# A change to a kernel

A Trainium2 kernel in raw Bass. Each change is traced through the code before it is run; then its result is given, and at the end why.

## The inputs

From the reference program:

~~~python
kernel_name = 'mk_adaln_d2_jaxref_r4_621a87'
~~~

The reference program's inputs, by name, type and shape:

~~~text
L0_attn_x: float32 [4, 1024, 256]
L0_attn_W_in: float32 [256, 1024]
L0_attn_conv_w: float32 [512, 4]
L0_attn_conv_b: float32 [512]
L0_attn_W_x: float32 [512, 33]
L0_attn_dt_w: float32 [512]
L0_attn_dt_b: float32 [512]
L0_attn_A_log: float32 [512, 16]
L0_attn_D: float32 [512]
L0_attn_W_out: float32 [512, 256]
L0_ffn_Wr: float32 [256, 8]
L0_ffn_W1: float32 [8, 256, 384]
L0_ffn_W2: float32 [8, 384, 256]
L0_ffn_W3: float32 [8, 256, 384]
L0_c: float32 [4, 256]
L0_wmod: float32 [256, 1536]
L1_attn_Wqkv: float32 [3072, 256]
L1_attn_Wo: float32 [256, 1024]
L1_ffn_gate_w: float32 [16, 256]
L1_ffn_w1: float32 [16, 256, 512]
L1_ffn_w2: float32 [16, 512, 256]
L1_c: float32 [4, 256]
L1_wmod: float32 [256, 1536]
~~~

## The kernel

This version passes the check below. Parts that the changes do not touch are left out, as marked.

~~~python
from contextlib import ExitStack
import numpy as np
import concourse.bass as bass
from concourse import mybir
ALU = mybir.AluOpType
ACT = mybir.ActivationFunctionType
F32 = mybir.dt.float32
U32, I32 = mybir.dt.uint32, mybir.dt.int32
AX_X = mybir.AxisListType.X
P = 128
B, T, E = 4, 1024, 256
TILES = B * T // P
TPB = T // P
KE = E // P
EPS_LN = 1e-5
DI, NS, DC = 512, 16, 4
MD = DI // P
CH = 512
CPB = T // CH
CT = CH // P
G = 2
NG = NS // G
STEPS = NS * MD
RING_B = 2
# ... lines 25 to 74 left out
def norm_rows(nc, dve, sh, half, rows, half_ready, row_ready, rows_freed):
    ring = rows.shape[1]
    with dve.Fori(0, B) as b:
# ... lines 78 to 82 left out
        def second_half(j):
# ... lines 84 to 86 left out
            nc.vector.scalar_tensor_tensor(out=rows[:, j % ring, :], in0=half[:, j % 4, :], scalar=sh.rstd[:, bass.ds(tile, 1)],
# ... lines 88 to 93 left out
def phase_mamba(nc, d, sh):
    with ExitStack() as ctx:
        sb = lambda name, shape: ctx.enter_context(nc.sbuf_tensor(name, shape, F32))
        ps = lambda name, shape: ctx.enter_context(nc.psum_tensor(name, shape, F32))
        sem = ctx.enter_context(Semaphores(nc, "ss_"))
        CHUNKS, HALVES, GH = B * CPB, MD // 2, NS // 2
# ... lines 100 to 106 stand in the diff
        WIDE = tuple(g for g in range(GH) if g not in TURNED)
        NT, NW = len(TURNED), len(WIDE)
        RING_DA, RING_DBX, RING_H, RING_B, RING_C = 4, 3, 6, 2, 3
# ... lines 110 to 123 left out
        state = sb("state", [P, STEPS])
        d_diag = sb("d_diag", [P, MD, P])
        xn = sb("xn", [P, CT, E])
        c_t, c_act = sb("c_t", [P, 2, KE, B]), sb("c_act", [P, 2, KE, B])
        mod_t, mod_a = sb("mod_t", [P, 2, KE, 6, B]), sb("mod_a", [P, KE, 2, B])
        taps = sh.mods[:, 0:2].rearrange("p k b e -> p (k b e)").rearrange("p (m j q) -> p m j q", m=MD, j=DC)
        a_log, off = sb("a_log", [P, MD, NS]), sb("off", [P, TILES])
        y_ps = [ps(f"y_ps{i}", [P, CH]) for i in range(2)]
        da_ps = [ps(f"da_ps{i}", [P, CH]) for i in range(RING_DA)]
# ... lines 133 to 140 stand in the diff
        PE_BACK, PE_CONV, ACT_CONV, ACT_BACK = (15, 18, 32, 39), (3, 11, 14, 16), (13, 22, 25, 29), (26, 29, 43, 46)
        ACT_Y, ACT_OUT, ACT_Z, ACT_MAIN, ACT_SILU = 3, (35, 39), (6, 12), (9, 17, 20, 26), 32
        ACT_RAW, ACT_SOFT, ACT_BC, ACT_NEXT, ACT_XN, ACT_TURN = (42, 43, 44, 45), 50, 40, (52, 55), (36, 39, 53, 55), (58, 59)
        DVE_OUT, DVE_RSTD, ACT_KEEP = (47, 50), 31, 6
        PE_LEAD, PE_UT, ACT_UT, ACT_DIAG = 8, (1, 5, 17, 25), (7, 12, 31, 34), (4, 12)
        POOL_W, POOL_GATE, POOL_DELTA, POOL_U, POOL_OWN = 7, (7, 13), 14, 15, 2
# ... lines 147 to 153 stand in the diff
        c_loaded = [sem(f"c_loaded{i}") for i in range(RING_C)]
        x_in = [sem(f"x_in{i}") for i in range(6)]
        wmod_in, small_in, main_in, z_in = [sem("wmod_in0"), sem("wmod_in1")], sem("small_in"), sem("main_in"), sem("z_in")
        block = ctx.enter_context(nc.Block())
        half_of = lambda s: s // HS
        group_of = lambda s: s % HS // GS
        is_own = lambda s: group_of(s) in OWN
        m_of = lambda s: half_of(s) * 2 + s % 2
        gate_of = lambda c, hf: gate[:, 0:2] if hf == 0 else gate[:, 2 + c % 2 * 2:4 + c % 2 * 2]
# ... lines 163 to 168 left out
        def scans_to(c, s):
            return c * STEPS + s + 1
        def groups_to(c, hf, g):
            return c * GC + hf * GH + g + 1
        def wide_to(c, hf, g):
            return (c * HALVES + hf) * NW + WIDE.index(g) + 1
        def turned_at(c, s):
            return ((c * HALVES + half_of(s)) * NT + TURNED.index(group_of(s))) * GS + s % GS
        def ut_at(c, hf, par):
            return (c * HALVES + hf) * 2 + par + 1
        def hc_at(c, s):
            return ((c * HALVES + half_of(s)) * NV + OTHER.index(group_of(s))) * GS + s % GS
# ... lines 181 to 185 left out
        def _(sp):
# ... lines 187 to 198 left out
            def load_b_t(c):
# ... lines 200 to 202 left out
                for j in range(CT):
                    for i, g in enumerate(TURNED):
                        rows = d["bc_rows"][c, 2 * g:2 * g + 2, j * P:(j + 1) * P].rearrange("n p -> p n")
                        sp.dma_start(b_t[:, c % 2, j, 2 * i:2 * i + 2], rows, allow_slow_non_contiguous=True).then_inc(S["b_t_in"], 16)
            def load_c(c, hf, g):
                at = groups_to(c, hf, g) - 1
                if at >= RING_C:
# ... lines 210 to 213 left out
                    else:
                        sp.wait_ge(S["hc_ready"], hc_at(bc, bh * HS + bg * GS + GS - 1) + 1)
# ... lines 216 to 226 left out
            def store_x(c):
                sp.wait_ge(S["out_added"], (c + 1) * 2)
                rows = d["sums0"][c * CH:(c + 1) * CH, :].rearrange("(j p) e -> p j e", p=P)
                sp.dma_start(rows, sh.x[:, c * CT:(c + 1) * CT]).then_inc(sh.x_stored, 16)
            def load_w(b):
                sp.wait_ge(S["out_done"], b * CPB * 2)
                sp.dma_start(sh.w_out[:], d["L0_attn_W_out"].rearrange("(k p) f -> p k f", p=P)).then_inc(S["w_loaded"], 16)
            xt = token_tiles(d["L0_attn_x"])
            w_in = d["L0_attn_W_in"].rearrange("(k p) f -> p k f", p=P)
            sp.dma_start(c_t[:], d["cT"]).then_inc(S["c_in"], 16)
# ... lines 237 to 244 left out
            sp.dma_start(a_log[:], d["L0_attn_A_log"].rearrange("(m p) n -> p m n", p=P)).then_inc(S["a_in"], 16)
            sp.dma_start(sh.x[:, CT:TPB], xt[:, CT:TPB]).then_inc(x_in[1], 16)
            sp.dma_start(wmod[1], d["L1_wmod"].rearrange("(k p) f -> p k f", p=P)).then_inc(wmod_in[1], 16)
            for b in range(1, B):
                sp.dma_start(sh.x[:, b * TPB:(b + 1) * TPB], xt[:, b * TPB:(b + 1) * TPB]).then_inc(x_in[1 + b], 16)
            sp.dma_start(sh.w_out[:], d["L0_attn_W_out"].rearrange("(k p) f -> p k f", p=P)).then_inc(S["w_loaded"], 16)
# ... lines 251 to 257 left out
            sp.wait_ge(S["mod_copied"], 1)
            sp.dma_start(d["mod_rows"].rearrange("l j b e -> (j b) l e"), mod_rows).then_inc(S["mod_stored"], 16)
            for c in range(CHUNKS):
                for i in range(GC):
# ... lines 262 to 271 left out
                    if c == 0 and i == 2:
                        sp.wait_ge(S["mod_stored"], 16)
                        sp.dma_start(sh.mods[:, 2], d["mod_rows"][0, 2].partition_broadcast(P)).then_inc(S["g_in"], 16)
                        sp.wait_ge(S["zeros_set"], 1)
                        for rows in (d["slots1"][FILL1 * P * CHUNKS:], d["out"][B * T:], d["sums0"][B * T:], d["more0"][B * T:]):
                            sp.dma_start(rows.rearrange("(a p) e -> p a e", p=P), zeros_over(rows.shape[0] // P, rows.shape[1])).then_inc(S["filled"], 16)
                    if i + 1 == GC and c + 1 < CHUNKS:
# ... lines 279 to 287 left out
                    if i == 8 and c == CHUNKS - 1:
                        sp.wait_ge(S["conv_summed"], (CHUNKS - 1) * MD)
                        sp.wait_ge(S["w_ready"], B)
                        load_mods(sp, d, sh, 0, 1, sh.route_mods_in)
            sp.wait_ge(S["filled"], 16 * ((FILL1 // 2 + CT // 2) * CHUNKS + 4))
            store_x(CHUNKS - 1)
        @block.tensor
        def _(pe):
            def mod_product(l, a, b):
                if a == 0:
                    pe.wait_ge(wmod_in[l], 16)
# ... lines 299 to 308 stand in the diff
                    for k in range(KE):
                        mm = nc.tensor.transpose(rows_ps[:, l, k * P:(k + 1) * P], mod_t[:, l, k].rearrange("p j b -> p (j b)"), sh.ident[:])
                mm.then_inc(S["turned_mod"], 1)
            def bank_free(c, use):
# ... lines 313 to 315 left out
                elif use in ("main0", "main1"):
# ... lines 317 to 320 left out
                elif use in ("main2", "main3", "bc", "delta"):
# ... lines 322 to 324 left out
                    elif user < 2:
                        pe.wait_ge(S["conv_done"], (c - 1) * MD + user + 1)
                    elif c == 1:
# ... lines 328 to 330 left out
                elif use in ("back0", "back1"):
                    par = int(use[4])
                    if c + 1 < CHUNKS:
# ... lines 334 to 336 left out
                elif use in ("back2", "back3"):
# ... lines 338 to 341 left out
                    else:
                        pe.wait_ge(S["y_copied"], c * MD + int(use[4]) - 1)
                elif use in ("early0", "early1"):
                    pe.wait_ge(S["z_copied"], c * MD + int(use[5]) + 3)
                elif use in ("late0", "late1"):
                    if c:
                        pe.wait_ge(S["y_copied"], (c - 1) * MD + int(use[4]) + 3)
                    else:
                        pe.wait_ge(S["conv_done"], int(use[4]) + 3)
                elif use in ("z0", "z1"):
                    par = int(use[1])
                    if c:
                        pe.wait_ge(S["y_copied"], (c - 1) * MD + par + 1)
# ... lines 355 to 363 left out
            def turn(c, j):
# ... lines 365 to 369 left out
                for k in range(KE):
                    mm = nc.tensor.transpose(proj_ps[k][:, j * P:(j + 1) * P], xn[:, n % CT, k * P:(k + 1) * P], sh.ident[:])
                mm.then_inc(S["xn_turned"], 1)
            def project(c, m):
# ... lines 374 to 380 left out
                for k in range(KE):
                    mm = nc.tensor.matmul(proj_ps[m % 2][:], sh.w_in[:, k, m * P:(m + 1) * P], h_in[:, c % 2, k, :],
                                          start=(k == 0), stop=(k == KE - 1))
                mm.then_inc(S["main_done" if m < MD else "z_done"], 1)
            def convolve(c, m):
# ... lines 386 to 388 left out
                for j in range(DC - 1):
                    mm = nc.tensor.matmul(proj_ps[m % 2][:], taps[:, m, j, :], x_main[:, m % 2, j:j + CH], start=False, stop=(j == DC - 2),
                                          skip_group_check=True)
                mm.then_inc(S["conv_summed"], 1)
            def turn_back(c, m):
                bank_free(c, f"back{m}")
                pe.wait_ge(S["y_taken"], c * MD + m + 1)
                bank = proj_ps[m % 2]
                for j in range(CT):
                    mm = nc.tensor.transpose(bank[:, j * P:(j + 1) * P], u[:, c % 2, m, j * P:(j + 1) * P], sh.ident[:])
                mm.then_inc(S["y_turned"], 1)
            def turn_u(c, hf, par):
                bank_free(c, f"{('early', 'late')[hf]}{par}")
                pe.wait_ge(S["u_ready"], c + 2 if c else hf + 1)
                for j in range(2):
                    for m in range(2):
                        at = slice((2 * par + j) * P, (2 * par + j + 1) * P)
                        mm = nc.tensor.transpose(proj_ps[par][:, (2 * j + m) * P:(2 * j + m + 1) * P], u[:, c % 2, 2 * hf + m, at], sh.ident[:])
                mm.then_inc(S["u_turned"], 1)
            def turned_product(c, s):
# ... lines 409 to 412 left out
                at = c * STEPS + s - RING_DA
                bc, bs = at // STEPS, at % STEPS
# ... lines 415 to 420 left out
                for j in range(CT):
                    mm = nc.tensor.matmul(da_ps[s % RING_DA][:, j * P:(j + 1) * P], u_t[:, j, i % 2, :],
                                          b_diag[:, TURNED.index(group_of(s)) * 2 + i // 2, j, :], start=(j == 0), stop=(j == CT - 1), skip_group_check=True)
                mm.then_inc(S["turned_ready"], 1)
            def bc_product(c):
                bank_free(c, "bc")
                for k in range(MD):
                    if c == 0:
                        pe.wait_ge(S["conv_act"], k + 1)
                    elif k == 0:
                        pe.wait_ge(S["conv_act"], c + MD)
                    mm = nc.tensor.matmul(proj_ps[0][0:1 + 2 * NS, :], sh.w_x[:, k, :], x_conv[:, place_of(c, k), :],
                                          start=(k == 0), stop=(k == MD - 1))
                mm.then_inc(S["bc_done"], 1)
            def delta_product(c):
                bank_free(c, "delta")
                if c == 0:
                    pe.wait_ge(S["one_set"], 1)
# ... lines 439 to 446 stand in the diff
                if first and halves:
                    pe.wait_ge(S["y_taken"], (halves - 1) * 2 + par + 1)
                if first:
                    for j in range(CT):
                        at = slice(j * P, (j + 1) * P)
                        nc.tensor.matmul(y_ps[par][:, at], x_conv[:, place_of(c, hf * 2 + par), at], d_diag[:, hf * 2 + par, :], start=(j == 0), stop=False)
# ... lines 453 to 456 left out
                else:
                    at = hc_at(c, hf * HS + g * GS + i)
                    pe.wait_ge(S["hc_ready"], at + 1)
                    source, done = hc[:, at % RING_H, :], S["summed"]
                for j in range(CT):
                    at = slice(j * P, (j + 1) * P)
                    mm = nc.tensor.matmul(y_ps[par][:, at], source[:, at], sh.ident[:], start=False, stop=(last and j == CT - 1), is_transpose=True)
                mm.then_inc(done, 1)
            def out_product(c, pair):
                pe.wait_ge(S["y_gated"], (c + 1) * HALVES)
                pe.wait_ge(S["w_ready"], c // CPB + 1)
                bank_free(c, f"out{pair}")
                for i in range(2):
                    j = pair * 2 + i
                    for k in range(MD):
                        nc.tensor.matmul(proj_ps[pair][:, i * E:(i + 1) * E], u[:, c % 2, k, j * P:(j + 1) * P], sh.w_out[:, k, :],
                                         start=(k == 0), stop=False)
                    mm = nc.tensor.matmul(proj_ps[pair][:, i * E:(i + 1) * E], sh.ident[:], sh.x[:, c * CT + j, :], start=False, stop=True)
                mm.then_inc(S["out_done"], 1)
            LAST = CHUNKS - 1
            def last_first_blocks(j):
                pair, i = j // 2, j % 2
                if i == 0:
                    pe.wait_ge(S["hc_ready"], hc_at(LAST, STEPS - RING_DA + pair) + 1)
                    pe.wait_ge(S["y_gated"], LAST * HALVES + 1)
                    pe.wait_ge(S["w_ready"], B)
                out = da_ps[pair][:, i * E:(i + 1) * E]
                nc.tensor.matmul(out, sh.ident[:], sh.x[:, LAST * CT + j, :], start=(i == 0), stop=False, skip_group_check=True)
# ... lines 485 to 505 stand in the diff
            project(0, MD)
            mod_product(1, 2, 6)
            turn_mod()
            project(0, MD + 1)
            for j in range(CT):
                turn(1, j)
            pe.wait_ge(S["diag_set"], MD)
            for c in range(CHUNKS):
                for k in range(STEPS):
# ... lines 515 to 522 stand in the diff
                        turn_u(c, 0, PE_UT.index(k))
                    if c + 1 < CHUNKS:
                        if k in PE_MAIN:
                            project(c + 1, PE_MAIN.index(k))
# ... lines 527 to 534 left out
                    if c + 1 < CHUNKS:
# ... lines 536 to 540 left out
                        turn_back(c, PE_BACK.index(k) - 2)
                    if c + 1 < CHUNKS:
                        if k in PE_NEXT:
# ... lines 544 to 553 stand in the diff
        def _(act):
            def deviation(n):
                at = slice(*NORM_PARTS[n])
# ... lines 557 to 562 left out
                    act.wait_ge(S["xn_turned"], n - CT + 1)
                nc.scalar.activation(xn[:, n % CT, :], sh.x[:, n, :], ACT.Identity, bias=off[:, n:n + 1],
                                     scale=sh.rstd[:, n:n + 1]).then_inc(S["xn_ready"], 1)
# ... lines 566 to 572 stand in the diff
                nc.scalar.activation(h_in[:, c % 2, k, :], proj_ps[k][:], ACT.Identity, bias=mod_t[:, 0, k, 0, b:b + 1],
                                     scale=mod_t[:, 0, k, 1, b:b + 1]).then_inc(S["h_set"], 1)
            def take_main(c, m):
# ... lines 576 to 579 left out
                elif c == 1 and m < 2:
                    act.wait_ge(S["first_conv"], m + 3)
                elif c:
# ... lines 583 to 585 left out
                ins = nc.scalar.copy(x_main[:, m % 2, DC - 1:], proj_ps[m % 2][:])
                if c % CPB == 0:
                    ins = nc.scalar.copy(tail[:, m, :], proj_ps[m % 2][:, CH - DC + 1:])
                ins.then_inc(S["head_set"], 1)
                act.wait_ge(S["head_set"], at + 1)
                nc.scalar.activation(proj_ps[m % 2][:], proj_ps[m % 2][:], ACT.Identity, bias=sh.vecs[:, 0, m:m + 1],
                                     scale=sh.conv_w[:, m, DC - 1:DC]).then_inc(S["main_copied"], 1)
            def take_conv(c, m):
                act.wait_ge(S["conv_summed"], (c - 1) * MD + m + 1)
                nc.scalar.copy(x_conv[:, place_of(c, m), :], proj_ps[m % 2][:]).then_inc(S["conv_done"], 1)
            def take_back(c, m):
                act.wait_ge(S["y_turned"], c * MD + m + 1)
                nc.scalar.copy(u[:, c % 2, m, :], proj_ps[m % 2][:]).then_inc(S["y_copied"], 1)
# ... lines 599 to 606 left out
            def take_z(c, m):
                act.wait_ge(S["z_done"], c * MD + m + 1)
                if m < 2 and c >= 1:
                    act.wait_ge(S["y_gated"], (c - 1) * HALVES + 1)
                elif m >= 2 and c >= 2:
                    act.wait_ge(S["y_gated"], (c - 1) * HALVES)
                nc.scalar.copy(gate_of(c, m // 2)[:, m % 2, :], proj_ps[m % 2][:]).then_inc(S["z_copied"], 1)
            def silu_z(c):
                act.wait_ge(S["z_copied"], (c + 1) * MD)
                both = gate[:].rearrange("p (h m) t -> p h m t", m=2)[:, 0:2 + c % 2:1 + c % 2]
                nc.scalar.activation(both, both, ACT.Silu).then_inc(S["z_act"], 1)
            def copy_bc(c):
# ... lines 619 to 622 left out
                nc.scalar.copy(bc_sb[:], proj_ps[0][0:1 + 2 * NS, :]).then_inc(S["bc_copied"], 1)
# ... lines 624 to 636 left out
            def decay(c, s):
# ... lines 638 to 642 left out
                if c == 0 and s == 0:
                    act.wait_ge(S["a_set"], 1)
                if c == 0 and s == 2:
                    act.wait_ge(S["mod_copied"], 1)
                if c == 0 and s == 3:
                    act.wait_ge(S["mod_ready"], 2)
                at = c * STEPS + s - RING_DA
                if at >= 0:
# ... lines 651 to 654 left out
                    elif not is_turned(s) or bc % CPB == 0:
                        act.wait_ge(S["hc_ready"], hc_at(bc, bs) + 1)
                        if bc % CPB == 0:
                            nc.scalar.copy(state[:, bs:bs + 1], da_ps[s % RING_DA][:, CH - 1:CH]).then_inc(S["states_kept"], 1)
                            act.wait_ge(S["states_kept"], hc_at(bc // CPB, bs) + 1)
                out = da_ps[s % RING_DA][:]
                if is_turned(s):
                    group = c * GC + s // GS
                    if s % GS == 0:
                        act.wait_ge(S["scanned"], (group - RING_DBX + 1) * GS)
# ... lines 665 to 667 left out
            def spread_b(c, i):
                if i == 0:
                    act.wait_ge(S["b_t_in"], (c + 1) * CT * NT * 16)
                    if c == 0:
                        act.wait_ge(S["ident_set"], 2)
# ... lines 673 to 677 left out
            def take_u_t(c, hf, par):
                act.wait_ge(S["u_turned"], ut_at(c, hf, par))
                if hf == 1 and par == 0:
                    act.wait_ge(S["turned_ready"], (c * HALVES + 1) * NT * GS)
                elif c and par == 0:
                    act.wait_ge(S["turned_ready"], c * HALVES * NT * GS)
                nc.scalar.copy(u_t[:, 2 * par:2 * par + 2], proj_ps[par][:].rearrange("p (j m t) -> p j m t", j=2, m=2)).then_inc(S["u_t_set"], 1)
            def keep_own(c, hf, g):
                first = hf * HS + g * GS
                act.wait_ge(S["scanned"], scans_to(c, first + GS - 1))
                nc.scalar.copy(state[:, first:first + GS], own_h[:].rearrange("p n m t -> p (n m) t")[:, :, CH - 1]).then_inc(S["own_kept"], 1)
            def take_y(c, m):
                hf, par = m // 2, m % 2
                act.wait_ge(S["summed"], ((c * HALVES + hf) * NV + NV - 1) * GS + 2 + par + 1)
                if par == 0:
                    act.wait_ge(S["dbx_ready"], wide_to(c, hf, WIDE[-1]))
                nc.scalar.copy(u[:, c % 2, m, :], y_ps[par][:]).then_inc(S["y_taken"], 1)
            def take_out(c, pair):
                tile = c * CT + 2 * pair
                act.wait_ge(S["out_done"], c * 2 + pair + 1)
                bank = da_ps[pair] if c == CHUNKS - 1 else proj_ps[pair]
                nc.scalar.copy(sh.x[:, tile:tile + 2, :], bank[:].rearrange("p (i e) -> p i e", i=2)).then_inc(S["out_added"], 1)
            act.dma_start(wmod[0], d["L0_wmod"].rearrange("(k p) f -> p k f", p=P)).then_inc(wmod_in[0], 16)
            act.dma_start(sh.w_in[:, :, 0:DI], d["L0_attn_W_in"].rearrange("(k p) f -> p k f", p=P)[:, :, 0:DI]).then_inc(main_in, 16)
            act.wait_ge(S["c_in"], 16)
            nc.scalar.activation(c_act[:], c_t[:], ACT.Silu).then_inc(S["c_ready"], 1)
# ... lines 704 to 708 left out
            act.wait_ge(S["zeros_set"], 1)
# ... lines 710 to 716 left out
            act.wait_ge(S["a_in"], 16)
            nc.scalar.activation(a_log[:], a_log[:], ACT.Exp).then_inc(S["a_exp"], 1)
# ... lines 719 to 722 left out
            for c in range(CHUNKS):
                for s in range(STEPS):
# ... lines 725 to 754 left out
                    if s in ACT_BACK[2:4]:
                        take_back(c, ACT_BACK.index(s) - 2)
                    if c + 1 < CHUNKS:
# ... lines 758 to 761 left out
                    if c and s in ACT_BACK[0:2]:
                        take_back(c - 1, ACT_BACK.index(s) + 2)
                    if c and s in ACT_OUT:
                        take_out(c - 1, ACT_OUT.index(s))
                    if c + 1 < CHUNKS:
# ... lines 767 to 774 left out
                    if c + 2 < CHUNKS:
                        if s in ACT_XN:
                            norm(c + 2, ACT_XN.index(s))
                        if s in ACT_TURN:
# ... lines 779 to 784 stand in the diff
        def _(pool):
            def product(c, hf, g):
                at, row = groups_to(c, hf, g) - 1, wide_to(c, hf, g) - 1
                if c == 0 and g == 0:
                    pool.wait_ge(S["u_ready"], hf + 1)
                elif hf == 0 and g == 0:
                    pool.wait_ge(S["u_ready"], c + 2)
                if at == 1:
                    pool.wait_ge(S["mod_done"], 2)
                pool.wait_ge(b_loaded[row % RING_B], 16 * (row // RING_B + 1))
                if at >= RING_DBX:
                    pool.wait_ge(S["scanned"], (at - RING_DBX + 1) * GS)
                pair = u[:, c % 2, 2 * hf:2 * hf + 2, :].rearrange("p (o m) t -> p o m t", o=1).broadcast_to([P, 2, 2, CH])
                rows = b_all[:, row % RING_B].rearrange("p n (o t) -> p n o t", o=1).broadcast_to([P, 2, 2, CH])
                nc.gpsimd.tensor_tensor(dbx[:, at % RING_DBX], pair, rows, ALU.mult).then_inc(S["dbx_ready"], 1)
            def own_output(c, hf, g):
                at = groups_to(c, hf, g) - 1
                pool.wait_ge(S["scanned"], (at + 1) * GS)
                if c % CPB == 0:
                    pool.wait_ge(S["own_kept"], (c // CPB * HALVES + hf) * NO + OWN.index(g) + 1)
                pool.wait_ge(c_loaded[at % RING_C], 16 * (at // RING_C + 1))
                rows = c_all[:, at % RING_C].rearrange("p n (o t) -> p n o t", o=1).broadcast_to([P, 2, 2, CH])
                nc.gpsimd.tensor_tensor(own_h[:], own_h[:], rows, ALU.mult).then_inc(S["own_ready"], 1)
# ... lines 808 to 810 left out
            def scale_out(b):
                pool.wait_ge(S["w_loaded"], b * 16 + 16)
# ... lines 813 to 815 left out
                nc.gpsimd.tensor_tensor(sh.w_out[:], sh.w_out[:], g_a, ALU.mult).then_inc(S["w_ready"], 1)
# ... lines 817 to 838 left out
            def gate_y(c, hf):
                pool.wait_ge(S["y_copied"], (c * HALVES + hf + 1) * 2)
                if hf == 0:
                    pool.wait_ge(S["z_act"], c + 1)
                pair = u[:, c % 2, 2 * hf:2 * hf + 2, :]
                nc.gpsimd.tensor_tensor(pair, pair, gate_of(c, hf), ALU.mult).then_inc(S["y_gated"], 1)
            nc.gpsimd.memset(sh.ident[:], 0.0).then_inc(S["ident_set"], 1)
            pool.wait_ge(S["ident_set"], 1)
            nc.gpsimd.affine_select(out=sh.ident[:], in_=sh.ident[:], compare_op=ALU.not_equal, fill=1.0, base=0,
                                    pattern=[[-1, P]], channel_multiplier=1).then_inc(S["ident_set"], 1)
            nc.gpsimd.memset(sh.zeros[:], 0.0).then_inc(S["zeros_set"], 1)
            nc.gpsimd.memset(one[:], 1.0).then_inc(S["one_set"], 1)
            pool.wait_ge(S["ident_set"], 2)
# ... lines 852 to 855 left out
            for c in range(CHUNKS):
                for i in range(GC):
# ... lines 858 to 868 left out
                    if c and i == POOL_GATE[0]:
                        gate_y(c - 1, 1)
                    if i == POOL_GATE[1]:
                        gate_y(c, 0)
                    if c + 1 < CHUNKS and i == POOL_DELTA:
# ... lines 874 to 879 stand in the diff
                xm, w, bank = x_main[:, m % 2, j:j + CH], sh.conv_w[:, m, j:j + 1], proj_ps[m % 2][:]
                if j == 0:
                    dve.wait_ge(S["main_copied"], m + 1)
                else:
                    dve.wait_ge(S["conv_chain"], m * (DC - 2) + j)
                out = x_conv[:, m, :] if j == DC - 2 else bank
                ins = nc.vector.scalar_tensor_tensor(out=out, in0=xm, scalar=w, in1=bank, op0=ALU.mult, op1=ALU.add)
# ... lines 887 to 892 left out
            link_norm, link_mod = link_on(dve, S["norm_chain"]), link_on(dve, S["mod_chain"])
# ... lines 894 to 910 left out
                    ins = nc.vector.bn_stats(sh.stats[:, i, :], sh.x[:, i, :])
                link_norm(ins)
            def finish_mod(l):
# ... lines 914 to 925 stand in the diff
            def scan(c, s):
                at, hf, g, i, par = c * GC + s // GS, half_of(s), group_of(s), s % GS, s % 2
                dve.wait_ge(S["da_ready"], scans_to(c, s))
                if is_turned(s):
                    dve.wait_ge(S["turned_ready"], turned_at(c, s) + 1)
                elif i == 0:
                    dve.wait_ge(S["dbx_ready"], wide_to(c, hf, g))
                if c % CPB == 1:
                    if is_own(s):
                        if i == 0:
                            dve.wait_ge(S["own_kept"], (c // CPB * HALVES + hf) * NO + OWN.index(g) + 1)
                    else:
                        dve.wait_ge(S["states_kept"], hc_at(c // CPB, s) + 1)
                h = da_ps[s % RING_DA][:]
                out = h
                if is_own(s):
                    before = (c * HALVES + hf) * NO + OWN.index(g) - 1
                    if before < 0 and i == 0:
                        dve.wait_ge(S["mod_stored"], 16)
                    elif before >= 0:
                        dve.wait_ge(S["own_summed"], before * GS + i + 1)
# ... lines 947 to 952 left out
            def output(c, s):
                at, v = c * GC + s // GS, hc_at(c, s)
# ... lines 955 to 957 left out
                if s % GS == 0:
                    dve.wait_ge(c_loaded[at % RING_C], 16 * (at // RING_C + 1))
                nc.vector.tensor_tensor(hc[:, v % RING_H, :], da_ps[s % RING_DA][:], c_all[:, at % RING_C, s % GS // 2, :],
# ... lines 961 to 966 left out
            dve.wait_ge(x_in[0], 16)
            part_stats(0, CT)
            variance(0)
# ... lines 970 to 976 stand in the diff
                for j in range(DC - 1):
                    convolve(m, j)
            dve.wait_ge(x_in[1], 16)
# ... lines 980 to 985 stand in the diff
            finish_mod(1)
            copy_mod()
            for c in range(CHUNKS):
                for s in range(STEPS):
# ... lines 990 to 998 left out
                        finish_norm(2)
                    if c:
                        for pair, at in enumerate(DVE_OUT):
# ... lines 1002 to 1011 stand in the diff
    NE = EXPERTS0
    RT = 4
    with ExitStack() as ctx:
        sb = lambda name, shape, dt=F32: ctx.enter_context(nc.sbuf_tensor(f"rt_{name}", shape, dt))
        ps = lambda name, shape: ctx.enter_context(nc.psum_tensor(f"rt_{name}", shape, F32))
# ... lines 1017 to 1035 left out
        both = sb("both", [P, TILES, NE])
# ... lines 1037 to 1043 left out
        before = sb("before", [P, NE, TILES])
# ... lines 1045 to 1069 left out
        def _(sp):
            sp.dma_start(gate_w[:], d["L0_ffn_Wr"].rearrange("(k p) n -> p k n", p=P)).then_inc(gate_in, 16)
            with sp.Fori(0, B) as b:
                for th in range(CPB):
                    sp.wait_ge(row_ready, b * TPB + (th + 1) * CT + 4)
                    rows = d["rows0"][bass.ds(b * T + th * CH, CH), 0:E].rearrange("(j p) e -> p j e", p=P)
                    sp.dma_start(rows, row8[:, th * CT:(th + 1) * CT, :]).then_inc(rows_copied[th], 16)
# ... lines 1077 to 1272 left out
def phase_experts0(nc, d, sh):
    U = 4
    with ExitStack() as ctx:
        sb = lambda name, shape: ctx.enter_context(nc.sbuf_tensor(f"e0_{name}", shape, F32))
        ps = lambda name, shape: ctx.enter_context(nc.psum_tensor(f"e0_{name}", shape, F32))
# ... lines 1278 to 1288 left out
        y_ps = [ps(f"y_ps{i}", [P, E]) for i in range(2)]
        x_in = [sem(f"x_in{i}") for i in range(U)]
        x_turned, x_copied, w_copied, h_done, silu_done, prod_done, y_done, y_copied, steps_set, weight_chain, gate_chain = (
# ... lines 1292 to 1441 left out
def phase_experts1(nc, d, sh):
    S1 = CAP1 // P
    HALF = CAP1 // 2
    with ExitStack() as ctx:
        sb = lambda name, shape: ctx.enter_context(nc.sbuf_tensor(f"e1_{name}", shape, F32))
        ps = lambda name, shape: ctx.enter_context(nc.psum_tensor(f"e1_{name}", shape, F32))
# ... lines 1448 to 1460 left out
        y_ps = [ps(f"y_ps{i}", [P, E]) for i in range(2)]
# ... lines 1462 to 1464 left out
        x_turned, x_copied, h_done, h_act, y_done, y_copied = (sem(n) for n in "x_turned x_copied h_done h_act y_done y_copied".split())
# ... lines 1466 to 1620 left out
def phase_attention(nc, d, sh):
# ... lines 1622 to 1628 left out
    with ExitStack() as ctx:
        sb = lambda name, shape: ctx.enter_context(nc.sbuf_tensor(f"at_{name}", shape, F32))
        ps = lambda name, shape: ctx.enter_context(nc.psum_tensor(f"at_{name}", shape, F32))
# ... lines 1632 to 1635 left out
        rows = sb("rows", [P, 4, E])
# ... lines 1637 to 1656 left out
        chances, cand, rank, both, iota_e, scores = (sb(n, [P, TPB, NE]) for n in "chances cand rank both iota_e scores".split())
        mask = sb("mask", [P, 2, TPB, NE])
        run_on4 = sb("run_on4", [P, NE, CT])
        run_on, plus, before = (sb(n, [P, NE, TPB]) for n in "run_on plus before".split())
# ... lines 1661 to 1671 left out
        S = {n: sem(n) for n in names}
# ... lines 1673 to 1768 left out
        def bank(n):
# ... lines 1770 to 1775 left out
        def _(pe):
# ... lines 1777 to 1839 left out
            def batch(b, first_batch, last_batch):
# ... lines 1841 to 1884 left out
                def weigh(h, half, j):
# ... lines 1886 to 1893 left out
                    first = max(j - half * CT, 0) * P
# ... lines 1895 to 2466 left out
~~~

## The check

Each version is built for the chip and then run in the instruction-level simulator with its race detector on. The run must end, and the outputs must be finite and agree with the reference within bounds. A version can fail by a data race, a semaphore race, a deadlock, NaN or inf, wrong values, a read of memory that it has not written, or a refusal by the build. The simulator fills memory that was never written with NaN and refuses most reads of bytes that still belong to an earlier tile. The race detector takes semaphore waits and drains, with what follows from them, as order. Queue order serves between TensorE's matmuls and transposes, except in the row-tile case below; on another engine it does not order a compute instruction's write after an earlier compute instruction's read, whatever the distance. It also counts as data races, when nothing orders them, two engines on one PSUM bank and 32-partition quadrant, reads included; two matmuls from different row tiles of one tiling mode into one bank and quadrant; and two Pool instructions in which different Q7 cores both read or both write the same 16 partitions, the cores being counted from each operand's start partition. A wait on an engine's compute instruction covers its earlier compute instructions. Most reads of SBUF or PSUM bytes last written under another tensor's name are refused, padding included.

## Change 1, to the kernel above

~~~diff
--- before.py
+++ after.py
@@ -100,7 +100,7 @@
         HS, GS = 2 * NS, 4
         GC = HALVES * GH
         OWN = (1, 5)
-        PE_GROUPS, PE_GROUPS_LAST = (0, 2, 3, 1, 4, 6, 5, 7), (0, 2, 3, 1, 4, 5, 6, 7)
+        PE_GROUPS = (0, 2, 3, 1, 4, 6, 5, 7)
         OTHER = tuple(g for g in range(GH) if g not in OWN)
         NO, NV = len(OWN), len(OTHER)
         TURNED = (4,)
@@ -133,8 +133,10 @@
         proj_ps = [ps(f"proj_ps{i}", [P, CH]) for i in range(2)]
         wmod = (hc[:].rearrange("p r t -> p (r t)").rearrange("p (k f) -> p k f", k=KE),
                 dbx[:, 1:].rearrange("p r n m t -> p (r n m t)")[:, 0:KE * 6 * E].rearrange("p (k f) -> p k f", k=KE))
-        mod_a_ps, mod_s_ps = ([da_ps[3][:, l * 256 + at:l * 256 + at + KE * 2 * B].rearrange("p (k j b) -> p k j b", k=KE, j=2) for l in range(2)] for at in (64, 96))
-        mod_ps = [da_ps[3][:, l * 256:l * 256 + KE * 6 * B].rearrange("p (k j b) -> p k j b", k=KE, j=6) for l in range(2)]
+        mod_banks = (da_ps[3], y_ps[1])
+        mod_a_ps, mod_s_ps = ([bank[:, at:at + KE * 2 * B].rearrange("p (k j b) -> p k j b", k=KE, j=2) for bank in mod_banks] for at in (64, 96))
+        mod_ps = [bank[:, 0:KE * 6 * B].rearrange("p (k j b) -> p k j b", k=KE, j=6) for bank in mod_banks]
+        shift_ps = y_ps[0][:, 0:KE * 2 * B].rearrange("p (k j b) -> p k j b", k=KE, j=2)
         rows_ps = da_ps[2][0:6 * B].rearrange("p (l e) -> p l e", l=2)
         mod_rows = own_h[0:6 * B].rearrange("p n m t -> p (n m t)")[:, 0:2 * E].rearrange("p (l e) -> p l e", l=2)
         PE_OUT, PE_Z, PE_MAIN, PE_DELTA, PE_BC, PE_NEXT, PE_TURN = (28, 31), (0, 3), (2, 6, 7, 15), 31, 31, (41, 46), (47, 48, 49, 50)
@@ -147,7 +149,7 @@
         NORM_PARTS = ((0, CT), (CT, TPB), (TPB, TILES))
         names = ("u_turned u_t_set b_t_in b_diag_set turned_ready main_done main_copied conv_chain first_conv conv_summed conv_done conv_act taps_set z_done z_copied z_act bc_done delta_done bc_copied bc_stored raw_taken "
                  "soft_chain soft_ready delta_ready u_ready da_ready dbx_ready scanned states_kept own_kept hc_ready own_ready summed own_summed "
-                 "y_taken y_turned y_copied y_gated diag_set w_loaded w_ready c_in c_ready a_in a_exp a_set zeros_set ident_set mod_done mod_chain mod_ready turned_mod mod_copied mod_stored "
+                 "y_taken y_turned y_copied y_gated diag_set w_loaded w_ready c_in c_ready a_in a_exp a_set zeros_set ident_set shift_done shift_ready mod_done mod_chain mod_ready turned_mod mod_copied mod_stored "
                  "rest_stats rest_chain norm_chain norm_ready var_ready std_ready xn_ready xn_turned h_set one_set g_in out_done out_added head_set filled").split()
         S = {n: sem(n) for n in names}
         b_loaded = [sem(f"b_loaded{i}") for i in range(RING_B)]
@@ -299,10 +301,12 @@
                 for j in range(a, b):
                     for k in range(KE):
                         for kk in range(KE):
-                            mm = nc.tensor.matmul(mod_ps[l][:, k, j, :], wmod[l][:, kk, j * E + k * P:j * E + (k + 1) * P], c_act[:, l, kk, :],
+                            mm = nc.tensor.matmul((shift_ps if l == 0 and j < 2 else mod_ps[l])[:, k, j, :], wmod[l][:, kk, j * E + k * P:j * E + (k + 1) * P], c_act[:, l, kk, :],
                                                   start=(kk == 0), stop=(kk == KE - 1))
                 if b == 6:
                     mm.then_inc(S["mod_done"], 1)
+                elif l == 0 and b == 2:
+                    mm.then_inc(S["shift_done"], 1)
             def turn_mod():
                 pe.wait_ge(S["mod_ready"], 2)
                 for l in range(2):
@@ -439,8 +443,7 @@
                 pe.wait_ge(S["bc_copied"], c + 1)
                 nc.tensor.matmul(proj_ps[1][:], one[:], bc_sb[0:1, :], start=True, stop=True).then_inc(S["delta_done"], 1)
             def sum_states(c, k):
-                hf, i = k // HS, k % GS
-                g = (PE_GROUPS_LAST if c == LAST and hf == 1 else PE_GROUPS)[k % HS // GS]
+                hf, g, i = k // HS, PE_GROUPS[k % HS // GS], k % GS
                 par = i % 2
                 first, last = k % HS < 2, k % HS >= HS - 2
                 halves = c * HALVES + hf
@@ -485,21 +488,24 @@
                 for k in range(2):
                     nc.tensor.matmul(out, u[:, LAST % 2, k, j * P:(j + 1) * P], sh.w_out[:, k, :], start=False, stop=False, skip_group_check=True)
             def last_blocks(pair):
-                for k in range(2, MD):
-                    if pair == 0:
-                        pe.wait_ge(S["y_gated"], CHUNKS * HALVES + k - 2)
-                    for i in range(2):
-                        j = pair * 2 + i
+                if pair == 0:
+                    pe.wait_ge(S["y_gated"], CHUNKS * HALVES)
+                for i in range(2):
+                    j = pair * 2 + i
+                    for k in range(2, MD):
                         mm = nc.tensor.matmul(da_ps[pair][:, i * E:(i + 1) * E], u[:, LAST % 2, k, j * P:(j + 1) * P], sh.w_out[:, k, :],
                                               start=False, stop=(k == MD - 1), skip_group_check=True)
                 mm.then_inc(S["out_done"], 1)
             pe.wait_ge(S["c_ready"], 1)
-            mod_product(0, 0, 6)
+            mod_product(0, 0, 2)
+            mod_product(0, 2, 4)
             pe.wait_ge(S["ident_set"], 2)
             for j in range(CT):
                 turn(0, j)
             for m in range(MD):
                 project(0, m)
+                if m == 1:
+                    mod_product(0, 4, 6)
             mod_product(1, 0, 2)
             bc_product(0)
             delta_product(0)
@@ -515,8 +521,8 @@
                     sum_states(c, k)
                     if k + PE_LEAD < STEPS and is_turned(k + PE_LEAD):
                         turned_product(c, k + PE_LEAD)
-                    if c == LAST and STEPS - 4 <= k < STEPS - 2:
-                        last_first_blocks(k - STEPS + 4)
+                    if c == LAST and k >= STEPS - 3 and k < STEPS - 1:
+                        last_first_blocks(k - STEPS + 3)
                     if k in PE_Z:
                         project(c, MD + 2 + PE_Z.index(k))
                     if k in PE_UT[0:2]:
@@ -544,10 +550,10 @@
                             project(c + 1, MD + PE_NEXT.index(k))
                     if c + 2 < CHUNKS and k in PE_TURN:
                         turn(c + 2, PE_TURN.index(k))
-            last_first_blocks(2)
             for m in (2, 3):
                 turn_back(LAST, m)
-            last_first_blocks(3)
+            for j in range(2, CT):
+                last_first_blocks(j)
             for pair in range(2):
                 last_blocks(pair)
         @block.scalar
@@ -566,7 +572,7 @@
             def take_turned(c, k):
                 act.wait_ge(S["xn_turned"], (c + 1) * CT)
                 if c == 0:
-                    act.wait_ge(S["mod_ready"], 1)
+                    act.wait_ge(S["shift_ready"], 2)
                 elif c >= 2:
                     act.wait_ge(S["z_done"], (c - 1) * MD)
                 b = c // CPB
@@ -779,6 +785,8 @@
                             take_turned(c + 2, ACT_TURN.index(s))
             for m in (2, 3):
                 take_y(CHUNKS - 1, m)
+            for m in (2, 3):
+                take_back(CHUNKS - 1, m)
             for pair in range(2):
                 take_out(CHUNKS - 1, pair)
         @block.gpsimd
@@ -874,6 +882,7 @@
                         finish_delta(c + 1)
                     if c + 1 < CHUNKS and i == POOL_U:
                         multiply_u(c + 1)
+            gate_y(CHUNKS - 1, 1)
         @block.vector
         def _(dve):
             def convolve(m, j):
@@ -914,12 +923,17 @@
                 dve.wait_ge(S["mod_done"], l + 1)
                 rows, raw = (a.rearrange("p k (a r) b -> p k a r b", r=3) for a in (mod_t[:, l], mod_ps[l]))
                 a, s, gates = mod_a_ps[l], mod_s_ps[l], raw[:, :, :, 2, :]
-                link_mod(nc.vector.tensor_copy(mod_t[:, l], mod_ps[l]))
-                link_mod(nc.vector.tensor_scalar(rows[:, :, :, 1, :], raw[:, :, :, 1, :], 1.0, None, ALU.add))
+                first = 0 if l else 1
+                link_mod(nc.vector.tensor_copy(mod_t[:, l, :, 2 * first:], mod_ps[l][:, :, 2 * first:]))
+                link_mod(nc.vector.tensor_scalar(rows[:, :, first:, 1, :], raw[:, :, first:, 1, :], 1.0, None, ALU.add))
                 link_mod(nc.vector.scalar_tensor_tensor(out=a, in0=gates, scalar=-1.0, in1=rows[:, :, :, 2, :], op0=ALU.mult, op1=ALU.max))
                 link_mod(nc.vector.tensor_scalar(s, gates, 0.0, 2.0, ALU.is_ge, ALU.mult))
                 link_mod(nc.vector.tensor_scalar(mod_a[:], a, 0.25, None, ALU.max))
                 nc.vector.scalar_tensor_tensor(out=rows[:, :, :, 2, :], in0=s, scalar=1.0, in1=mod_a[:], op0=ALU.subtract, op1=ALU.mult).then_inc(S["mod_ready"], 1)
+            def finish_shift():
+                dve.wait_ge(S["shift_done"], 1)
+                nc.vector.tensor_copy(mod_t[:, 0, :, 0, :], shift_ps[:, :, 0, :]).then_inc(S["shift_ready"], 1)
+                nc.vector.tensor_scalar(mod_t[:, 0, :, 1, :], shift_ps[:, :, 1, :], 1.0, None, ALU.add).then_inc(S["shift_ready"], 1)
             def copy_mod():
                 dve.wait_ge(S["turned_mod"], 1)
                 nc.vector.tensor_copy(mod_rows, rows_ps).then_inc(S["mod_copied"], 1)
@@ -970,7 +984,7 @@
             dve.wait_ge(small_in, 48)
             dve.wait_ge(S["ident_set"], 2)
             finish_norm(0)
-            finish_mod(0)
+            finish_shift()
             for m in range(MD):
                 nc.vector.tensor_scalar(d_diag[:, m, :], sh.ident[:], sh.vecs[:, 3, m:m + 1], None, ALU.mult).then_inc(S["diag_set"], 1)
             for m in range(MD):
@@ -980,6 +994,7 @@
             part_stats(CT, TPB)
             variance(1)
             finish_norm(1)
+            finish_mod(0)
             dve.wait_ge(S["a_exp"], 1)
             nc.vector.tensor_scalar(sh.a_neg[:], a_log[:], -1.0, None, ALU.mult).then_inc(S["a_set"], 1)
             first_delta()
@@ -1002,10 +1017,6 @@
                             if s == at:
                                 out_stats(c - 1, pair)
                 output(c, STEPS - 1)
-            dve.wait_ge(S["z_act"], CHUNKS)
-            for m in (2, 3):
-                dve.wait_ge(S["y_turned"], (CHUNKS - 1) * MD + m + 1)
-                nc.vector.tensor_tensor(u[:, (CHUNKS - 1) % 2, m, :], proj_ps[m % 2][:], gate_of(CHUNKS - 1, 1)[:, m - 2, :], ALU.mult).then_inc(S["y_gated"], 1)
             for pair in range(2):
                 out_stats(CHUNKS - 1, pair)
 def phase_route(nc, d, sh):
~~~

### Trace

1. Hunks in order.
   - `PE_GROUPS_LAST` goes; the last half uses (0,2,3,1,4,6,5,7).
   - `mod_banks = (da_ps[3], y_ps[1])`: layer 1's products and its scratch move to `y_ps[1]`; new `shift_ps` lies in `y_ps[0]`.
   - New semaphores `shift_done`, `shift_ready`.
   - `mod_product` sends l=0, j<2 to `shift_ps` and increments `shift_done` at b==2.
   - `sum_states` drops the special order.
   - `last_blocks` waits once; the prologue splits layer 0's products into (0,2), (2,4), (4,6).
   - `last_first_blocks` moves to k=61, 62 and after `turn_back`.
   - `take_turned(0)` waits `shift_ready` 2.
   - ACT gains `take_back(LAST, 2..3)`; Pool gains `gate_y(LAST,1)`; DVE loses its gating tail.
   - `finish_mod` skips j<2 for l=0, `finish_shift` is added, and `finish_mod(0)` moves after `finish_norm(1)`.

2. Shapes. KE=2, B=4, so `mod_ps` takes 2*6*4=48 columns, scratch sits at 64..79 and 96..111, and `shift_ps` takes 16 columns. All fit 512. For l=0, `first`=1: the copy takes j=2..5; `rows[:, :, 1:, 1, :]` is a=1, r=1, thus j=4; the gates are j=2 and j=5. `finish_shift` supplies j=0 and j=1 (+1.0). Every j of `mod_t[:,0]` is written once, and no unwritten column of `da_ps[3]` is read: j=0,1 there are skipped. For l=1, `first`=0 gives the old ranges. Each DVE instruction still has at most one PSUM tensor input.

3. Increment counts. (0,0,2): b=2, l=0, `shift_done`=1. (0,2,4): none. (0,4,6): `mod_done`=1. (1,0,2): l=1, none. (1,2,6): `mod_done`=2. The waits are `shift_done` 1, then `mod_done` l+1, and Pool's `mod_done` 2 before overwriting `wmod[1]`'s bytes. The `wmod_in` wait sits at a==0 and runs first for each layer. The order on PE is thus consistent with every wait.

4. Does the prologue cycle? DVE runs `finish_norm(0)`, `finish_shift` (needing only PE's first product), diagonals, then convolutions. ACT's `take_turned(0,k)` needs `shift_ready` 2, which is available. PE then runs project 0, project 1, product (0,4,6), project 2, 3. Convolution m waits `main_copied`, which does not need `mod_ready`. `finish_mod(0)` later waits `mod_done` 1, already issued on PE before project 2. `first_delta` depends on later PE work that waits for nothing from `finish_mod(0)`. `finish_mod(1)` precedes `turn_mod`'s wait for `mod_ready` 2. No cycle in the printed lines.

5. Bank `y_ps[0]`: DVE reads it in `finish_shift`; PE next writes it in `sum_states(0,0)`, which for c=0 has no `y_taken` wait. Is that a conflict? `pe.wait_ge(S["diag_set"], MD)` stands before the loop, and the `diag_set` increments follow `finish_shift` on DVE; a wait covers earlier instructions of that engine. Closed.

6. Bank `y_ps[1]`: PE writes layer 1 in it while DVE may run `finish_mod(0)` on `da_ps[3]`; different banks. `finish_mod(1)` starts after `mod_done` 2. PE's next write is `sum_states(0,1)`, after `turn_mod` waited `mod_ready` 2, whose second increment is on the last instruction of `finish_mod(1)`. The start flag then clears the bank's written bits, as the Trainium skill's PSUM page says, so old sums do not leak.

7. Bank `da_ps[3]`: PE's (0,2,4) and (0,4,6) are over at `mod_done` 1; DVE then works there, and ACT's decay at c=0, s=3 waits `mod_ready` 2. `hc`, which carries `wmod[0]`, is written by DVE's `output` only after DVE waited `mod_done` 1. Ordered.

8. `mod_a` is shared by both `finish_mod` calls. The old long chain through ACT between them no longer starts from `mod_ready` 1. Can layer 1's write of `mod_a` overtake layer 0's last read? DVE queue order is not enough for that. But `link_mod` joins the earlier instructions of `finish_mod(1)` through `mod_chain`; its body is left out, yet the dependent copy, add and maximum in this function already rely on it for a wait. Such a wait covers the prior STT. Closed with that reliance.

9. `take_turned` reads `mod_t[:,0,k,0..1]`, produced by exactly the two increments of `shift_ready`. Later `finish_mod(0)` writes only j=2..5, disjoint bytes. `turn_mod` reads all of `mod_t` after `mod_ready` 2, which covers both functions on DVE.

10. Group order at the end. For c=7, hf=1, PE sums 4, 6, 5, 7. Group 6 needs `hc_ready`, group 5 `own_ready`. hc slots (six) needed by group 7 free up on group 6's sums, which come earlier still; DVE scans 5 before 6 and waits for own sums of group 1 only. `take_y`'s `summed` target counts OTHER groups: (15*6+5)*4+2+par+1, which is group 7's i=2+par in either order. Closed.

11. `last_first_blocks` at k=61 gives j=0, at 62 j=1. The j=0 wait is `hc_ready` for s=60, whose bank is `da_ps[0]`; j=2 waits for s=61, bank `da_ps[1]`. Those reads are DVE's last of those banks, since steps 60..63 are the final ring trip. `y_gated` LAST*2+1=15 comes from `gate_y(7,0)`. Only j=0 and j=2 carry `start=True`, first in their bank; j=1 and j=3 then find bits clear in their columns. The loop swap in `last_blocks` only reorders sums.

12. New tail. PE `turn_back(7,2)` waits `y_taken` 31 and, by the printed else branch, `y_copied` 29; m=3 waits 32 and 30. ACT does `take_y` 2, 3 (`y_taken` 31, 32), then `take_back` waits `y_turned` 31, 32 and raises `y_copied` to 31, 32. The write over `u` follows PE's transposing read by that wait. Pool's `gate_y(7,1)` waits (15+1)*2=32, then raises `y_gated` from 15 to 16. PE's `last_blocks` waits 16. ACT's `take_out` waits `out_done` 15, 16 after `take_back`, so ACT does not block its own feed. No cycle.

13. Pool's gate operand: `gate_of(7,1)` is gate[:,4:6]; `z_act` 8 was waited by Pool in `gate_y(7,0)`. All operands are SBUF, so legal for GpSimd, which has no PSUM port per the skill's PSUM page. Old `y_gated` reached 17 through DVE; the printed waiters now need at most 16. Pool's earlier reads of `u` in `product` precede `take_y` through `dbx_ready`. Removing DVE's block removes its `z_act` and `y_turned` waits; what follows, `out_stats`, concerns `sh.x` written by `take_out`, not those data.

14. Weighing: no fault found in the printed lines. The riskiest new access is PE's `sum_states(0,0)` and (0,1) into the borrowed `y_ps` banks, closed by `diag_set` MD and by `mod_ready` 2; next is the `mod_a` reuse, closed by the chain waits. The forecast is that the version passes, with left-out lines as the remaining risk.

Verdict before the run: it passes the check (chance of passing: 88 in 100).

### Result

The version passed the check.

## Why change 1 passed

A near version failed with a data race:

~~~text
PsumBankConflict: PSUM bank conflict (core 0): DVE READ(da_ps3) and the earlier PE WRITE(da_ps3) both use PSUM bank 5, partitions 0-31, and nothing orders them: the earlier instruction is PE instruction #16 and engine DVE is only synchronized with PE instructions through #8.
Prior Instruction I-728 :  PE Matmult out=[dt.float32@da_ps3_set+36:[[512, 128], [1, 4]]] in=[dt.float32@c_act_set+4:[[16, 128], [1, 4]], dt.float32@hc_set+2432:[[3072, 128], [1, 128]]] start_tensor_calc=False stop_tensor_calc=True tile_size=(128, 128) tile_position=(0, 0) 
[cut]
~~~

From that version to this one (the hunks that bear on the fault; 9 others are left out):

~~~diff
--- before.py
+++ after.py
@@ -134,6 +134,8 @@
         wmod = (hc[:].rearrange("p r t -> p (r t)").rearrange("p (k f) -> p k f", k=KE),
                 dbx[:, 1:].rearrange("p r n m t -> p (r n m t)")[:, 0:KE * 6 * E].rearrange("p (k f) -> p k f", k=KE))
-        mod_a_ps, mod_s_ps = ([da_ps[3][:, l * 256 + at:l * 256 + at + KE * 2 * B].rearrange("p (k j b) -> p k j b", k=KE, j=2) for l in range(2)] for at in (64, 96))
-        mod_ps = [da_ps[3][:, l * 256:l * 256 + KE * 6 * B].rearrange("p (k j b) -> p k j b", k=KE, j=6) for l in range(2)]
+        mod_banks = (da_ps[3], y_ps[1])
+        mod_a_ps, mod_s_ps = ([bank[:, at:at + KE * 2 * B].rearrange("p (k j b) -> p k j b", k=KE, j=2) for bank in mod_banks] for at in (64, 96))
+        mod_ps = [bank[:, 0:KE * 6 * B].rearrange("p (k j b) -> p k j b", k=KE, j=6) for bank in mod_banks]
+        shift_ps = y_ps[0][:, 0:KE * 2 * B].rearrange("p (k j b) -> p k j b", k=KE, j=2)
         rows_ps = da_ps[2][0:6 * B].rearrange("p (l e) -> p l e", l=2)
         mod_rows = own_h[0:6 * B].rearrange("p n m t -> p (n m t)")[:, 0:2 * E].rearrange("p (l e) -> p l e", l=2)
@@ -300,5 +302,5 @@
                     for k in range(KE):
                         for kk in range(KE):
-                            mm = nc.tensor.matmul(mod_ps[l][:, k, j, :], wmod[l][:, kk, j * E + k * P:j * E + (k + 1) * P], c_act[:, l, kk, :],
+                            mm = nc.tensor.matmul((shift_ps if l == 0 and j < 2 else mod_ps[l])[:, k, j, :], wmod[l][:, kk, j * E + k * P:j * E + (k + 1) * P], c_act[:, l, kk, :],
                                                   start=(kk == 0), stop=(kk == KE - 1))
                 if b == 6:
@@ -927,6 +933,6 @@
             def finish_shift():
                 dve.wait_ge(S["shift_done"], 1)
-                nc.vector.tensor_copy(mod_t[:, 0, :, 0, :], mod_ps[0][:, :, 0, :]).then_inc(S["shift_ready"], 1)
-                nc.vector.tensor_scalar(mod_t[:, 0, :, 1, :], mod_ps[0][:, :, 1, :], 1.0, None, ALU.add).then_inc(S["shift_ready"], 1)
+                nc.vector.tensor_copy(mod_t[:, 0, :, 0, :], shift_ps[:, :, 0, :]).then_inc(S["shift_ready"], 1)
+                nc.vector.tensor_scalar(mod_t[:, 0, :, 1, :], shift_ps[:, :, 1, :], 1.0, None, ALU.add).then_inc(S["shift_ready"], 1)
             def copy_mod():
                 dve.wait_ge(S["turned_mod"], 1)
~~~

The easiest break is `finish_shift`, which starts on `shift_done` after only 8 matmuls (2 values of j, 2 of k, 2 of kk) while PE goes straight on to `mod_product(0, 2, 4)`. The passing version gives the early products their own bank: `shift_ps = y_ps[0][:, 0:KE * 2 * B]`, chosen by `shift_ps if l == 0 and j < 2 else mod_ps[l]`. DVE thus reads `y_ps[0]` while PE writes `da_ps[3]`.

The near version's `finish_shift` read `mod_ps[0]`, in `da_ps3`. Its message says DVE is synchronized with PE only through #8 and meets #16. The printed operands identify #16: output column 36 = 24 + 3*4 gives k=1, j=3, and input 2432 = 1536 + 768 + 128 gives kk=1. That is the eighth matmul of `mod_product(0, 2, 4)`. The DVE instruction itself is cut, so `finish_shift` as reader is likely. The deciding rule is the check's, shared by the PSUM page: two engines on one bank and quadrant need an order, even at different columns.

The borrowed bank is safe afterwards: `pe.wait_ge(S["diag_set"], MD)` covers the earlier `finish_shift` reads before `sum_states` writes `y_ps[0]`, and `mod_ready` 2, awaited in `turn_mod`, covers `y_ps[1]`.

On a chip. No chip run of this version is shown, and a pass in the simulator leaves that open.

The trace in hindsight. Steps 5 and 6 decide the reuse of the two `y_ps` banks. No step puts the question the near version failed on, `finish_shift` against `mod_product(0, 2, 4)`; steps 1 and 7 only state the banks that answer it.

Step 2 is false in "Every j of `mod_t[:,0]` is written once": j=0, 1, 3 are written once, but 2, 4, 5 are copied and then rewritten. Step 10 is false in "free up on group 6's sums": with six slots, group 7's i=0 and 1 reuse the slots of group 4's i=2 and 3; only i=2 and 3 reuse group 6's.

Step 8 rested on the unprinted `link_on`, and steps 4 and 12 partly on left-out lines. The pass settles these doubts for the simulator only.

To carry over. When an early increment lets DVE read part of a matmul result sooner, check that PE's following matmuls write another PSUM bank, or that a later wait orders them; disjoint columns of one bank do not suffice.
